# A change to a kernel

A Trainium2 kernel in Tile for eight cores. Each change is traced through the code before it is run; then its result is given, and at the end why.

## The inputs

From the reference program:

~~~python
kernel_name = 'mk_prb_d2_jaxref_r8_03e24e'
~~~

The reference program's inputs, by name, type and shape, before any split over the cores:

~~~text
L0_attn_x: bfloat16 [8, 256, 128]
L0_attn_Wq: bfloat16 [128, 128]
L0_attn_bq: bfloat16 [128]
L0_attn_Wk: bfloat16 [128, 128]
L0_attn_bk: bfloat16 [128]
L0_attn_Wv: bfloat16 [128, 128]
L0_attn_bv: bfloat16 [128]
L0_attn_Wo: bfloat16 [128, 128]
L0_attn_bo: bfloat16 [128]
L0_ffn_gate_w: bfloat16 [8, 128]
L0_ffn_experts_gate_up: bfloat16 [8, 352, 128]
L0_ffn_experts_down: bfloat16 [8, 128, 176]
L0_ffn_shared_gate_w: bfloat16 [352, 128]
L0_ffn_shared_up_w: bfloat16 [352, 128]
L0_ffn_shared_down_w: bfloat16 [128, 352]
L0_ffn_shared_expert_gate_w: bfloat16 [1, 128]
L1_attn_Wq: bfloat16 [128, 1024]
L1_attn_bq: bfloat16 [1024]
L1_attn_Wkv: bfloat16 [128, 256]
L1_attn_bkv: bfloat16 [256]
L1_attn_Wo: bfloat16 [1024, 128]
L1_ffn_wg_red: bfloat16 [16, 128]
L1_ffn_wg: bfloat16 [8, 16]
L1_ffn_w1: bfloat16 [8, 128, 512]
L1_ffn_b1: bfloat16 [8, 512]
L1_ffn_w2: bfloat16 [8, 512, 128]
L1_ffn_b2: bfloat16 [8, 128]
~~~

## The kernel

This version passes the check below.

~~~python
import math
from contextlib import ExitStack
import numpy as np
import concourse.bass as bass
from concourse import mybir
import ml_dtypes
AF = mybir.ActivationFunctionType
ALU = mybir.AluOpType
BF = mybir.dt.bfloat16
HF = mybir.dt.float16
F32 = mybir.dt.float32
I32 = mybir.dt.int32
AX = mybir.AxisListType
EN = mybir.EngineType
NEG = -1.0e30
CAP = 64
NDYN = 3
NS = (8 + NDYN) * CAP
def input_shard_spec():
    return {"L0_attn_x": (("core_a", "core_b", "hbm"), None, None)}
class _Table:
    def __init__(self):
        self.parts, self.at, self.n = [], {}, 0
    def add(self, name, a, kind="f16"):
        a = np.asarray(a, np.float32)
        full = np.zeros((128, a.shape[1]), np.float32)
        full[: a.shape[0]] = a
        if kind == "f16":
            bits = full.astype(np.float16).view(np.uint16)
        elif kind == "bf16":
            bits = full.astype(ml_dtypes.bfloat16).view(np.uint16)
        else:
            bits = full.view(np.uint16)
        self.at[name] = (self.n, bits.shape[1], kind)
        self.parts.append(bits)
        self.n += bits.shape[1]
        if self.n % 2:
            self.parts.append(np.zeros((128, 1), np.uint16))
            self.n += 1
    def array(self):
        return np.ascontiguousarray(np.concatenate(self.parts, 1)).view(np.float16)
    def views(self, tile):
        dts = {"f16": HF, "bf16": BF, "f32": F32}
        out = {}
        for k, (o, n, kind) in self.at.items():
            ap = tile[:, o:o + n]
            out[k] = ap if kind == "f16" else ap.bitcast(dts[kind])
        return out
def _tables():
    p = np.arange(128)
    ta = _Table()
    eye = np.eye(128, dtype=np.float32)
    ta.add("ident", eye)
    ta.add("nident", -eye)
    h = np.arange(16)
    i, j = h % 4, h // 4
    ta.add("hm", (p[:, None] // 8 == h), "f32")
    ta.add("aug", (p[:, None] == 32 * j + 8 * ((i + 1) % 4)), "f32")
    tb = _Table()
    q, k = p[:, None], p[None, :]
    tb.add("mask_qk", np.where(k <= q, 0.0, NEG), "bf16")
    tb.add("mask_kq", np.where(q <= k, 0.0, NEG), "bf16")
    tb.add("ones", np.ones((128, 128)))
    tb.add("triu", (q < k))
    pos = np.arange(256, dtype=np.float32)[:, None]
    inv = np.exp(-math.log(10000.0) * np.arange(0, 128, 2, dtype=np.float32) / 128).astype(np.float32)
    ang = pos * inv[None, :]
    pe = np.zeros((256, 128), np.float32)
    pe[:, 0::2] = np.sin(ang)
    pe[:, 1::2] = np.cos(ang)
    tb.add("peT", np.ascontiguousarray(pe.T))
    e = np.arange(8)
    tb.add("lte", (e[:, None] < e[None, :]))
    tb.add("lti", (e[:, None] <= e[None, :]))
    tb.add("lt64", 64.0 * (e[:, None] < e[None, :]))
    tb.add("eidx", e[:, None])
    tb.add("iota64", np.broadcast_to(64.0 * np.arange(1, 4), (128, 3)))
    tb.add("offs", np.concatenate([0.0 * e, 64.0 * e, 512.0 - 64.0 - 64.0 * e])[None, :])
    tb.add("rev", np.broadcast_to(8.0 - e, (128, 8)))
    tb.add("iotab", np.broadcast_to(np.array([0, 1, 2, 99]), (128, 4)))
    tb.add("slot", p[:, None] + 128.0 * np.arange(6)[None, :], "f32")
    tb.add("iota", np.broadcast_to(np.arange(NS), (128, NS)))
    return ta, tb
def kernel(tc, ins, outs):
    nc = tc.nc
    out = outs[0]
    V, S_, G, T = nc.vector, nc.scalar, nc.gpsimd, nc.tensor
    ta, tb = _tables()
    ta_d = nc.inline_tensor(ta.array(), name="ta")
    tb_d = nc.inline_tensor(tb.array(), name="tb")
    with (
        nc.allow_non_contiguous_dma(reason="small weights"),
        nc.allow_low_precision(reason="16-bit operands"),
        tc.sbuf_pool(name="w", bufs=1) as wp,
        tc.sbuf_pool(name="work", bufs=2) as kp,
        tc.psum_pool(name="ps_s", bufs=2) as ps_s,
        tc.psum_pool(name="ps_st", bufs=2) as ps_st,
        tc.psum_pool(name="ps_o", bufs=1) as ps_o,
        tc.psum_pool(name="ps_m", bufs=3) as ps_m,
        ExitStack() as stack,
    ):
        stack.enter_context(tc.manual_schedule(engines={EN.PE, EN.Activation, EN.DVE, EN.SP, EN.Pool}))
        cnt = [0]
        def sb(shape, dt=BF, name=None, pool=wp, **kw):
            cnt[0] += 1
            return pool.tile(list(shape), dt, name=name or f"t{cnt[0]}", **kw)
        def pm(shape, dt=F32, pool=ps_m, tag="m"):
            cnt[0] += 1
            return pool.tile(list(shape), dt, name=f"pm{cnt[0]}", tag=tag)
        def mm(o, l, r, start=False):
            T.matmul(o, l, r, start=start, stop=True, skip_group_check=True)
        def col(ap):
            return ap.rearrange("(o c) -> o c", o=1)
        x_in = sb([128, 2, 128], name="x_in")
        tat = sb([128, ta.n], HF, name="tat")
        w0 = sb([128, 4, 128], name="w0")
        rg = sb([9, 128], name="rg")
        rb = sb([2, 128], name="rb")
        rc_ = sb([11, 128], name="rc_")
        bo = sb([128, 128], name="bo")
        guT = sb([128, 2816], name="guT")
        suT = sb([128, 2, 352], name="suT")
        dS = sb([128, 3, 128], name="dS")
        nc.sync.dma_start(out=x_in[:], in_=ins["L0_attn_x"][0].rearrange("(p t) c -> p t c", t=2))
        nc.scalar.dma_start(out=tat[:], in_=ta_d[:])
        nc.sync.dma_start(out=w0[:, 1, :], in_=ins["L0_attn_Wk"][:, :])
        nc.scalar.dma_start(out=w0[:, 0, :], in_=ins["L0_attn_Wq"][:, :])
        nc.gpsimd.dma_start(out=rb[0:1, :], in_=col(ins["L0_attn_bq"]))
        nc.gpsimd.dma_start(out=rb[1:2, :], in_=col(ins["L0_attn_bk"]))
        nc.gpsimd.dma_start(out=rg[8:9, :], in_=ins["L0_ffn_shared_expert_gate_w"][:, :])
        G.memset(bo[:].bitcast(F32), 0.0)
        nc.gpsimd.dma_start(out=bo[0:1, :], in_=col(ins["L0_attn_bo"]))
        nc.sync.dma_start(out=rg[0:8, :], in_=ins["L0_ffn_gate_w"][:, :])
        S_.preload_act_table_set("silu_and_others")
        nc.sync.dma_start_transpose(out=guT[:], in_=ins["L0_ffn_experts_gate_up"].rearrange("e i h -> (e i) h"))
        nc.sync.dma_start(out=w0[:, 2, :], in_=ins["L0_attn_Wv"][:, :])
        for w, nm in enumerate(("shared_gate_w", "shared_up_w")):
            nc.sync.dma_start_transpose(out=suT[:, w, :], in_=ins["L0_ffn_" + nm][:, :])
        nc.sync.dma_start(out=w0[:, 3, :], in_=ins["L0_attn_Wo"][:, :])
        nc.sync.dma_start(out=rc_[0:2, :], in_=ins["L1_attn_bkv"].rearrange("(h d) -> h d", d=128))
        nc.sync.dma_start(out=rc_[2:3, :], in_=col(ins["L0_attn_bv"]))
        nc.sync.dma_start(out=rc_[3:11, :], in_=ins["L1_attn_bq"].rearrange("(h d) -> h d", d=128))
        dnr = ins["L0_ffn_experts_down"].rearrange("e h i -> (e h) i")
        dA = sb([128, 8, 128], name="dA")
        dB = sb([128, 7, 128], name="dB")
        dC = sb([128, 8, 128], name="dC")
        nc.sync.dma_start_transpose(out=dA[:].rearrange("p e h -> p (e h)"), in_=dnr[:, 0:128])
        A = ta.views(tat)
        ident, nident = A["ident"], A["nident"]
        eps = sb([128, 1], F32, name="eps")
        V.memset(eps[:], 1e-5)
        junk = sb([128, 256], HF, name="junk")
        V.memset(junk[:].bitcast(F32), 0.0)
        mhalf = sb([128, 2], F32, name="mhalf")
        V.memset(mhalf[:], -0.5)
        onesb = sb([128, 128], HF, name="onesb")
        V.memset(onesb[:], 1.0)
        mx = sb([128, 4, 2, 128], HF, name="mx")
        V.memset(mx[:].bitcast(F32), 0.0)
        v0 = sb([128, 2, 16, 9], HF, name="v0")
        V.memset(v0[:, :, :, 8:9], 1.0)
        obank = ps_o.tile([128, 512], F32, name="obank", tag="o")
        fill = [True]
        def warm(n, bank=None):
            for _ in range(n):
                if bank is None:
                    mm(obank[:, 384:512], junk[:, 0:128], junk[:, 128:256], start=fill[0])
                    fill[0] = False
                else:
                    mm(bank[:], junk[:, 0:128], junk[:, 128:256], start=True)
        warm(32)
        def stats(src, tag):
            st = sb([128, 2, 6], F32, name=f"st{tag}")
            mv = sb([128, 2, 2], F32, name=f"mv{tag}")
            for t in range(2):
                V.bn_stats(st[:, t, :], src[:, t, :])
            for t in range(2):
                V.bn_aggr(mv[:, t, :], st[:, t, :])
            return mv
        def normalise(src, mv, rs, tag, dst):
            xn = sb([128, 2, 128], HF, name=f"xn{tag}")
            for t in range(2):
                V.tensor_scalar(xn[:, t, :], src[:, t, :], mv[:, t, 0:1], rs[:, t:t + 1], ALU.subtract, ALU.mult)
            pt = pm([128, 2, 128], HF)
            for t in range(2):
                T.transpose(pt[:, t, :], xn[:, t, :], ident)
            V.tensor_copy(dst, pt[:])
            return xn
        mv0 = stats(x_in, "0")
        rs0 = sb([128, 2], F32, name="rs0")
        ve0 = sb([128, 2], F32, name="ve0")
        V.tensor_scalar(ve0[:], mv0[:, :, 1], 1e-5, None, ALU.add)
        G.tensor_tensor(rs0[:], ve0[:], mhalf[:], ALU.pow)
        xnT = sb([128, 256], HF, name="xnT")
        xn = normalise(x_in, mv0, rs0, "0", xnT[:].rearrange("c (t p) -> c t p", t=2))
        pgw = pm([128, 9])
        mm(pgw[:], rg[:], ident[0:9, 0:9], start=True)
        gwT = sb([128, 9], name="gwT")
        S_.copy(gwT[:], pgw[:])
        pb0 = pm([128, 2])
        mm(pb0[:], rb[:], ident[0:2, 0:2], start=True)
        b0 = sb([128, 2], F32, name="b0")
        S_.copy(b0[:], pb0[:])
        warm(4)
        hh = sb([128, 4, 12, CAP], HF, name="hh")
        pq = pm([128, 256])
        mm(pq[:], w0[:, 0, :], xnT[:], start=True)
        pk = pm([128, 256])
        mm(pk[:], w0[:, 1, :], xnT[:], start=True)
        qT0 = sb([128, 256], HF, name="qT0")
        kT0 = sb([128, 256], HF, name="kT0")
        kx = sb([128, 16, 256], HF, name="kx")
        V.tensor_scalar(qT0[:], pq[:], b0[:, 0:1], None, ALU.add)
        S_.activation(kT0[:], pk[:], AF.Identity, bias=b0[:, 1:2])
        pl = pm([128, 2, 9])
        for t in range(2):
            mm(pl[:, t, :], xnT[:, t * 128:(t + 1) * 128], gwT[:], start=(t == 0))
        warm(18)
        lg = sb([128, 2, 9], F32, name="lg")
        S_.copy(lg[:], pl[:])
        def mask_k(eng, i, j):
            h = 4 * j + i
            eng.tensor_scalar(kx[:, h, :], kT0[:], A["hm"][:, h:h + 1], A["aug"][:, h:h + 1], ALU.mult, ALU.add)
        heads = [(i, j) for i in range(4) for j in range(4)]
        for n in range(2):
            mask_k(V, *heads[n])
        for n in range(2, 16):
            mask_k(G, *heads[n])
        sc0 = 1.0 / math.sqrt(8.0)
        po = obank[:, 0:288].rearrange("p (t h d) -> p t h d", t=2, h=16)
        on = sb([128, 2, 16, 8], HF, name="on")
        qm = sb([128, 4, 256], HF, name="qm")
        def l0_s(i, j):
            pss = ps_s.tile([128, 2, 256], F32, name=f"s{i}{j}", tag="s")
            for qt in range(2):
                mm(pss[:, qt, :], qT0[:, qt * 128:(qt + 1) * 128], kx[:, 4 * j + i, :], start=(qt == 0))
            return pss
        def l0_m(i, j, pss):
            V.reduce_max(mx[:, i, :, 32 * j + 8 * ((i + 1) % 4)], pss[:], axis=AX.X)
        def l0_neg(i, on_act):
            pn = pm([128, 256])
            if on_act:
                mm(pn[:], ident, qT0[:], start=True)
            for qt in range(2):
                mm(pn[:, qt * 128:(qt + 1) * 128], mx[:, i, qt, :], nident, start=(not on_act and qt == 0))
            if on_act:
                S_.copy(qm[:, i, :], pn[:])
            else:
                V.tensor_tensor(qm[:, i, :], qT0[:], pn[:], ALU.add)
        pTs = {}
        po2 = []
        def l0_exp(i, j):
            pst = ps_st.tile([128, 2, 256], F32, name=f"st{i}{j}", tag="st")
            for kt in range(2):
                mm(pst[:, kt, :], kx[:, 4 * j + i, kt * 128:(kt + 1) * 128], qm[:, i, :], start=(kt == 0))
            pT = sb([128, 2, 256], name=f"pT{i}{j}", pool=kp, tag="pT", bufs=3)
            S_.activation(pT[:], pst[:], AF.Exp, scale=sc0)
            pTs[i, j] = pT
        def l0_pv(i, j):
            h = 4 * j + i
            if (i, j) == (3, 0):
                po2.append(pm([128, 2, 4, 9]))
            pT = pTs.pop((i, j))
            for qt in range(2):
                for kt in range(2):
                    o = po[:, qt, h, :] if i < 3 else po2[0][:, qt, j, :]
                    mm(o, pT[:, kt, qt * 128:(qt + 1) * 128], v0[:, kt, h, :],
                       start=(i in (0, 3) and j == 0 and qt == 0 and kt == 0))
        def l0_norm(lo, hi):
            n = hi - lo
            rec = sb([128, 2, 4, n], F32, name=f"rec{lo}")
            po5 = po.rearrange("p t (j i) d -> p t j i d", i=4)
            on5 = on[:].rearrange("p t (j i) d -> p t j i d", i=4)
            src = po5[:, :, :, lo:hi, :] if lo < 3 else po2[0][:].unsqueeze(3)
            V.reciprocal(rec[:], src[:, :, :, :, 8])
            for t in range(2):
                V.tensor_tensor(on5[:, t, :, lo:hi, :], src[:, t, :, :, 0:8],
                                rec[:, t].unsqueeze(3).to_broadcast([128, 4, n, 8]), ALU.mult)
        hT = sb([128, 15, 256], HF, name="hT")
        sg = sb([128, 15, 256], HF, name="sg")
        xw = sb([128, 9, 256], HF, name="xw")
        def up(o, which, c, src):
            if c < 8:
                e = c
                mm(o[:, :], guT[:, e * 352 + 176 * which:e * 352 + 176 * which + 128], src(e), start=True)
            elif c < 12:
                for s in range(2):
                    e = 2 * (c - 8) + s
                    f = e * 352 + 176 * which + 112
                    mm(o[64 * s:64 * s + 64, :], guT[:, f:f + 64], src(e), start=True)
            else:
                mm(o[:, :], suT[:, which, 112 * (c - 12):112 * (c - 12) + 128], src(8), start=True)
        PAIRS = [(0, 2), (2, 2), (4, 2), (6, 2), (8, 2), (10, 2), (12, 2), (14, 1)]
        def ffn_g(p):
            c, n = PAIRS[p]
            pg = pm([128, n, 256], pool=ps_st, tag="st")
            for s in range(n):
                up(pg[:, s, :], 0, c + s, lambda e: xnT[:])
            S_.activation(sg[:, c:c + n, :], pg[:], AF.Silu)
        def ffn_u(p):
            c, n = PAIRS[p]
            pu = pm([128, n, 256], pool=ps_s, tag="s")
            for s in range(n):
                up(pu[:, s, :], 1, c + s, lambda e: xw[:, e, :])
            V.tensor_tensor(hT[:, c:c + n, :], sg[:, c:c + n, :], pu[:], ALU.mult)
        def down(pa, p):
            c0, n = PAIRS[p]
            for c in range(c0, c0 + n):
                for t in range(2):
                    ts = slice(t * 128, (t + 1) * 128)
                    if c < 8:
                        l, r = hT[0:112, c, ts], dA[0:112, c, :]
                    elif c < 12:
                        l, r = hT[:, c, ts], dB[:, 2 * (c - 8), :]
                    else:
                        k = 112 if c < 14 else 128
                        l, r = hT[0:k, c, ts], dS[0:k, c - 12, :]
                    mm(pa[:, t, :], l, r)
        top = sb([128, 2, 8], F32, name="top")
        for t in range(2):
            V.max(top[:, t, :], lg[:, t, 0:8])
        ex = sb([128, 2, 9], F32, name="ex")
        V.tensor_copy(ex[:, :, 8:9], lg[:, :, 8:9])
        V.tensor_tensor(ex[:, :, 0:8], lg[:, :, 0:8], top[:, :, 0:1].to_broadcast([128, 2, 8]), ALU.subtract)
        th = sb([128, 2, 9], F32, name="th")
        S_.activation(th[:], ex[:], AF.Tanh, scale=0.5)
        msk = sb([128, 2, 8], F32, name="msk")
        V.tensor_tensor(msk[:], lg[:, :, 0:8], top[:, :, 1:2].to_broadcast([128, 2, 8]), ALU.is_ge)
        s00 = l0_s(0, 0)
        l0_m(0, 0, s00)
        num = sb([128, 2, 9], F32, name="num")
        V.tensor_scalar(num[:], th[:], 1.0, None, ALU.add)
        den = sb([128, 2, 8], F32, name="den")
        V.tensor_scalar(den[:], th[:, :, 0:8], -1.0, 1.0, ALU.mult, ALU.add)
        V.reciprocal(den[:], den[:])
        s01 = l0_s(0, 1)
        ffn_g(0)
        ffn_g(1)
        l0_m(0, 1, s01)
        ee = sb([128, 2, 8], F32, name="ee")
        V.tensor_tensor(ee[:], num[:, :, 0:8], den[:], ALU.mult)
        wt = sb([128, 2, 9], HF, name="wt")
        V.tensor_scalar(wt[:, :, 8:9], num[:, :, 8:9], 0.5, None, ALU.mult)
        ssum = sb([128, 2], F32, name="ssum")
        V.reduce_sum(ssum[:], ee[:], axis=AX.X)
        V.tensor_tensor(ee[:], ee[:], msk[:], ALU.mult)
        V.reciprocal(ssum[:], ssum[:])
        s02 = l0_s(0, 2)
        ffn_g(2)
        V.tensor_tensor(wt[:, :, 0:8], ee[:], ssum[:].unsqueeze(2).to_broadcast([128, 2, 8]), ALU.mult)
        l0_m(0, 2, s02)
        ffn_g(3)
        s03 = l0_s(0, 3)
        pwt = pm([9, 2, 128], HF)
        for t in range(2):
            T.transpose(pwt[:, t, :], wt[:, t, :], ident)
        wT = sb([9, 256], HF, name="wT")
        S_.copy(wT[:], pwt[:].rearrange("e t n -> e (t n)"))
        wd = tc.dram_tile([9, 256], HF, name="wd")
        wb = sb([128, 9, 256], HF, name="wb")
        nc.sync.dma_start(out=wd[:, :], in_=wT[:])
        for lo, hi in ((0, 3), (3, 9)):
            nc.sync.dma_start(out=wb[:, lo:hi, :], in_=wd[lo:hi, :].partition_broadcast(128))
        nc.sync.dma_start_transpose(out=dB[:].rearrange("p e h -> p (e h)"), in_=bass.AP(
            tensor=dnr.tensor, offset=dnr.offset + 112, ap=[[176, 896], [1, 128]]))
        nc.sync.dma_start_transpose(out=dC[:].rearrange("p e h -> p (e h)"), in_=dnr[:, 48:176])
        b1s = sb([128, 512], name="b1s")
        b2f = sb([128, 128], name="b2f")
        G.memset(b1s[:], 0.0)
        G.memset(b2f[:], 0.0)
        for e in range(9):
            G.tensor_tensor(xw[:, e, :], xnT[:], wb[:, e, :], ALU.mult)
        l0_m(0, 3, s03)
        ffn_g(4)
        s10 = l0_s(1, 0)
        l0_m(1, 0, s10)
        pv = pm([128, 2, 128])
        for t in range(2):
            mm(pv[:, t, :], xnT[:, t * 128:(t + 1) * 128], w0[:, 2, :], start=(t == 0))
        S_.copy(v0[:, :, :, 0:8], pv[:].rearrange("p t (h d) -> p t h d", d=8))
        ffn_g(5)
        s11 = l0_s(1, 1)
        l0_neg(0, False)
        l0_m(1, 1, s11)
        ffn_g(6)
        prc = pm([128, 11])
        mm(prc[:], rc_[:], ident[0:11, 0:11], start=True)
        bc = sb([128, 11], F32, name="bc")
        V.tensor_copy(bc[:], prc[:])
        bk1 = sb([128, 1], F32, name="bk1")
        G.tensor_scalar(bk1[:], bc[:, 0:1], 1.0 / math.sqrt(128.0), None, ALU.mult)
        bkv1, bq1 = bc[:, 0:2], bc[:, 3:11]
        bvh = sb([128, 1], HF, name="bvh")
        V.tensor_copy(bvh[:], prc[:, 2:3])
        s12 = l0_s(1, 2)
        l0_m(1, 2, s12)
        ffn_g(7)
        s13 = l0_s(1, 3)
        l0_m(1, 3, s13)
        S_.preload_act_table_set("natural_log_exp_and_others")
        wgr = sb([16, 128], name="wgr")
        nc.sync.dma_start(out=wgr[:], in_=ins["L1_ffn_wg_red"][:, :])
        wg = sb([8, 16], name="wg")
        nc.sync.dma_start(out=wg[:], in_=ins["L1_ffn_wg"][:, :])
        tbt = sb([128, tb.n], HF, name="tbt")
        nc.sync.dma_start(out=tbt[:], in_=tb_d[:])
        B = tb.views(tbt)
        wkv1 = sb([128, 256], name="wkv1")
        nc.sync.dma_start(out=wkv1[:], in_=ins["L1_attn_Wkv"][:, :])
        wq1 = sb([128, 1024], name="wq1")
        nc.sync.dma_start(out=wq1[:], in_=ins["L1_attn_Wq"][:, :])
        wo1 = sb([128, 8, 128], name="wo1")
        nc.sync.dma_start(out=wo1[:], in_=ins["L1_attn_Wo"].rearrange("(h d) e -> d h e", d=128))
        for j in range(3):
            nc.sync.dma_start_transpose(out=dS[:, j, :], in_=ins["L0_ffn_shared_down_w"][:, 112 * j:112 * j + 128])
        nc.sync.dma_start(out=b1s[0:8, :], in_=ins["L1_ffn_b1"][:, :])
        nc.sync.dma_start(out=b2f[0:8, :], in_=ins["L1_ffn_b2"][:, :])
        w1 = sb([128, 8, 512], name="w1")
        nc.sync.dma_start(out=w1[:], in_=ins["L1_ffn_w1"].rearrange("e c f -> c e f"))
        w2 = sb([128, 8, 4, 128], name="w2")
        nc.sync.dma_start(out=w2[:], in_=ins["L1_ffn_w2"].rearrange("e (p k) c -> p e k c", k=4))
        G.tensor_copy(dB[64:128, 0:7:2, :], dC[64:128, 1:8:2, :])
        P1 = sb([128, 8, 384], HF, name="P1")
        peq = sb([128, 8, 256], HF, name="peq")
        for h in range(8):
            G.tensor_scalar(peq[:, h, :], B["peT"], bq1[:, h:h + 1], None, ALU.add)
        oT1 = sb([128, 8, 256], HF, name="oT1")
        E64 = sb([128, 12, CAP], HF, name="E64")
        G.memset(E64[:], 0.0)
        G.tensor_copy(E64[0:8, 0:8, :], ident[0:8, 0:8].unsqueeze(2).to_broadcast([8, 8, CAP]))
        pa = pm([128, 2, 128])
        for t in range(2):
            mm(pa[:, t, :], ident, x_in[:, t, :], start=(t == 0))
            mm(pa[:, t, :], onesb[:], bo[:])
        l0_m(*heads[8], l0_s(*heads[8]))
        for n, (i, j) in enumerate(heads):
            if n == 0:
                l0_exp(i, j)
            if n < 7:
                l0_m(*heads[9 + n], l0_s(*heads[9 + n]))
            if n > 0:
                l0_exp(i, j)
            if n in (1, 5, 9):
                l0_neg(1 + n // 4, n < 9)
            if n == 2:
                for t in range(2):
                    mm(pa[:, t, :], bvh[:].to_broadcast([128, 128]), w0[:, 3, :])
            if 7 <= n < 15:
                ffn_u(n - 7)
            if n >= 9:
                down(pa, n - 9)
            if n > 1:
                l0_pv(*heads[n - 2])
            if n == 15:
                l0_norm(0, 3)
            if n == 6:
                wgf = sb([8, 16], F32, name="wgf")
                ss = sb([8, 1], F32, name="ss")
                V.tensor_tensor(wgf[:], wg[:], wg[:], ALU.mult)
                V.reduce_sum(ss[:], wgf[:], axis=AX.X)
                V.tensor_scalar(ss[:], ss[:], 1e-8, None, ALU.max)
            if n == 8:
                S_.activation(ss[:], ss[:], AF.Ln)
                S_.activation(ss[:], ss[:], AF.Exp, scale=-0.5)
                wgu = sb([8, 16], HF, name="wgu")
                V.tensor_scalar(wgu[:], wg[:], ss[:], None, ALU.mult)
            if n == 10:
                pgu = pm([16, 8])
                mm(pgu[:], wgu[:], ident[0:8, 0:8], start=True)
                wguT = sb([16, 8], HF, name="wguT")
                V.tensor_copy(wguT[:], pgu[:])
            if n == 12:
                pgm = pm([128, 8])
                mm(pgm[:], wgr[:], wguT[:], start=True)
                gm = sb([128, 8], HF, name="gm")
                V.tensor_copy(gm[:], pgm[:])
        l0_pv(*heads[14])
        down(pa, 7)
        l0_pv(*heads[15])
        l0_norm(3, 4)
        fb = pm([128, 128])
        warm(8, fb)
        pot = [pm([128, 128], HF, pool=(ps_s, ps_st)[t], tag=("s", "st")[t]) for t in range(2)]
        oT = [sb([128, 128], HF, name=f"oT{t}") for t in range(2)]
        for t in range(2):
            T.transpose(pot[t][:], on[:, t].rearrange("p h d -> p (h d)"), ident)
        S_.copy(oT[0][:], pot[0][:])
        V.tensor_copy(oT[1][:], pot[1][:])
        warm(3, fb)
        x1 = sb([128, 2, 128], F32, name="x1")
        st1 = sb([128, 2, 6], F32, name="st1")
        mv1 = sb([128, 2, 2], F32, name="mv1")
        xc = sb([128, 2, 128], HF, name="xc")
        dg = sb([128, 2, 128], HF, name="dg")
        for t in range(2):
            mm(pa[:, t, :], oT[t][:], w0[:, 3, :])
        for t in range(2):
            V.bn_stats(st1[:, t, :], pa[:, t, :])
        for t in range(2):
            V.bn_aggr(mv1[:, t, :], st1[:, t, :])
        for t in range(2):
            V.tensor_scalar(xc[:, t, :], pa[:, t, :], mv1[:, t, 0:1], None, ALU.subtract)
        warm(20, fb)
        rs1 = sb([128, 2], F32, name="rs1")
        ve1 = sb([128, 2], F32, name="ve1")
        S_.activation(ve1[:], mv1[:, :, 1], AF.Ln, bias=eps[:])
        S_.activation(rs1[:], ve1[:], AF.Exp, scale=-0.5)
        ynT = sb([128, 256], HF, name="ynT")
        yn = sb([128, 2, 128], HF, name="yn")
        V.tensor_scalar(dg[:, 0, :], ident, rs1[:, 0:1], None, ALU.mult)
        S_.mul(dg[:, 1, :], ident, rs1[:, 1:2])
        pyn = [pm([128, 128]), pm([128, 128], pool=ps_s, tag="s")]
        for t in range(2):
            mm(pyn[t][:], xc[:, t, :], dg[:, t, :], start=True)
        warm(4, fb)
        S_.copy(ynT[:, 0::2], pyn[0][:])
        V.tensor_copy(ynT[:, 1::2], pyn[1][:])
        for t in range(2):
            G.tensor_scalar(yn[:, t, :], xc[:, t, :], rs1[:, t:t + 1], None, ALU.mult)
        qT = sb([128, 8, 256], HF, name="qT")
        k1 = sb([128, 256], HF, name="k1")
        v1 = sb([128, 2, 128], HF, name="v1")
        sc1 = 1.0 / math.sqrt(128.0)
        def q_pair(h, on_act, pool=ps_m, tag="m"):
            pq1 = pm([128, 2, 256], pool=pool, tag=tag)
            for s in range(2):
                mm(pq1[:, s, :], wq1[:, (h + s) * 128:(h + s + 1) * 128], ynT[:], start=(s == 0))
            if on_act:
                mm(pq1[:], ident, peq[:, h:h + 2, :])
                S_.copy(qT[:, h:h + 2, :], pq1[:])
            else:
                V.tensor_tensor(qT[:, h:h + 2, :], peq[:, h:h + 2, :], pq1[:], ALU.add)
        GR = [(1, 0, 2), (1, 2, 2), (0, 0, 4), (1, 4, 2), (1, 6, 2), (0, 4, 4)]
        nm = sb([128, 16], F32, name="nm")
        rsum = sb([128, 16], F32, name="rsum")
        Pq = sb([128, 6, 512], HF, name="Pq")
        ss_ = {}
        def gcol(g):
            return sum(n for _, _, n in GR[:g])
        def scores(g):
            qt, h0, n = GR[g]
            w = 512 // n
            pool, tag = ((ps_s, "s"), (ps_st, "st"))[g % 2]
            pss = pm([128, n, w], pool=pool, tag=tag)
            for s in range(n):
                mm(pss[:, s, :], qT[:, h0 + s, qt * 128:qt * 128 + 128], k1[:, 0:w], start=(s == 0))
            mm(pss[:, :, w - 128:w], ident, B["mask_qk"].unsqueeze(1).to_broadcast([128, n, 128]))
            ss_[g] = pss
        def rowmax(g):
            c, n = gcol(g), GR[g][2]
            V.reduce_max(nm[:, c:c + n], ss_[g][:], axis=AX.X, negate=True)
        def expo(g):
            c, n = gcol(g), GR[g][2]
            w = 512 // n
            for s in range(n):
                S_.activation(Pq[:, g, s * w:(s + 1) * w], ss_[g][:, s, :], AF.Exp, bias=nm[:, c + s:c + s + 1],
                              accum_out=rsum[:, c + s:c + s + 1])
        def recip(g):
            c, n = gcol(g), GR[g][2]
            V.reciprocal(rsum[:, c:c + n], rsum[:, c:c + n])
        def scale(g, eng, rec=True):
            c, n = gcol(g), GR[g][2]
            w = 512 // n
            if eng is V and rec:
                recip(g)
            for s in range(n):
                p = Pq[:, g, s * w:(s + 1) * w]
                eng.tensor_scalar(p, p, rsum[:, c + s:c + s + 1], None, ALU.mult)
        pts = {}
        def turn(g):
            n = GR[g][2]
            w = 512 // n
            pt = pm([128, n, w], HF)
            for s in range(n):
                for kt in range(w // 128):
                    o = w - 128 * (kt + 1)
                    lo = s * w + kt * 128
                    T.transpose(pt[:, s, o:o + 128], Pq[:, g, lo:lo + 128], ident)
            pts[g] = pt
        def turned(g, on_act):
            qt, h0, n = GR[g]
            src = pts[g][:]
            if qt == 0:
                dst = P1[:, h0:h0 + 4, 128:256]
            else:
                base = P1[:, h0:h0 + 2, 0:128]
                dst = bass.AP(tensor=base.tensor, offset=base.offset, ap=[base.ap[0], [384, 2], [256, 2], [1, 128]])
                src = src.rearrange("p s (b q) -> p s b q", b=2)
            (S_.copy if on_act else V.tensor_copy)(dst, src)
        def l1_o(h, on_act):
            po1 = pm([128, 2, 256])
            for s in range(2):
                mm(po1[:, s, :], v1[:, 0, :], P1[:, h + s, 128:384], start=(s == 0))
            for s in range(2):
                mm(po1[:, s, 128:256], v1[:, 1, :], P1[:, h + s, 0:128])
            if on_act:
                S_.activation(oT1[:, h:h + 2, :], po1[:], AF.Identity, bias=bkv1[:, 1:2])
            else:
                V.tensor_scalar(oT1[:, h:h + 2, :], po1[:], bkv1[:, 1:2], None, ALU.add)
        acc = obank[:, 0:256].rearrange("p (t c) -> p t c", t=2)
        first = [True]
        def l1_proj(h):
            for t in range(2):
                mm(acc[:, t, :], oT1[:, h, t::2], wo1[:, h, :], start=first[0])
                first[0] = False
        xg = sb([128, NS], HF, name="xg")
        def gather(lo, hi, on_act=False):
            pxg = pm([128, hi - lo])
            for t in range(2):
                mm(pxg[:], yn[:, t, :], D[:, t, lo:hi], start=(t == 0))
            (S_.copy if on_act else V.tensor_copy)(xg[:, lo:hi], pxg[:])
        ups = {}
        def up_bias(b0_, n, k, pool, tag):
            ph = pm([128, n * CAP], pool=pool, tag=tag)
            mm(ph[:], b1s[:, k::4], E64f[:, b0_ * CAP:(b0_ + n) * CAP], start=True)
            ups[b0_, k] = ph
        def up_main(b0_, n, m, k):
            ph = ups[b0_, k]
            for b in range(b0_, b0_ + m):
                mm(ph[:, (b - b0_) * CAP:(b - b0_ + 1) * CAP], w1k(b, k), xg[:, b * CAP:(b + 1) * CAP])
            S_.activation(hh[:, k, b0_:b0_ + n, :].rearrange("p b s -> p (b s)"), ph[:], AF.Gelu)
        E64f = E64[:].rearrange("e b s -> e (b s)")
        pk1 = pm([128, 256])
        mm(pk1[:], wkv1[:, 0:128], ynT[:], start=True)
        mm(pk1[:], ident, B["peT"])
        S_.activation(k1[:], pk1[:], AF.Identity, bias=bk1[:], scale=sc1)
        pq1 = [pm([128, 2, 128], pool=(ps_m, ps_s)[t], tag="ms"[t]) for t in range(2)]
        for t in (1, 0):
            for h in range(2):
                mm(pq1[t][:, h, :], wq1[:, h * 128:(h + 1) * 128], ynT[:, 128 * t:128 * t + 128], start=(h == 0))
            if t == 1:
                V.tensor_tensor(qT[:, 0:2, 128:256], peq[:, 0:2, 128:256], pq1[1][:], ALU.add)
        mm(pq1[0][:], ident, peq[:, 0:2, 0:128])
        S_.copy(qT[:, 0:2, 0:128], pq1[0][:])
        S_.copy(x1[:], pa[:])
        q_pair(2, False, ps_st, "st")
        scores(0)
        pl1 = pm([128, 2, 8], pool=ps_s, tag="s")
        for t in range(2):
            mm(pl1[:, t, :], ynT[:, t::2], gm[:], start=(t == 0))
        rowmax(0)
        m1 = sb([128, 2], F32, name="m1")
        V.reduce_max(m1[:], pl1[:], axis=AX.X)
        scores(1)
        l1 = sb([128, 2, 8], F32, name="l1")
        V.tensor_tensor(l1[:], pl1[:], m1[:].unsqueeze(2).to_broadcast([128, 2, 8]), ALU.subtract)
        rowmax(1)
        rev = B["rev"].unsqueeze(1).to_broadcast([128, 2, 8])
        ohr = sb([128, 2, 8], HF, name="ohr")
        V.scalar_tensor_tensor(ohr[:], l1[:], 0.0, rev, ALU.is_ge, ALU.mult)
        expo(0)
        scores(2)
        q_pair(4, True)
        rowmax(2)
        om = sb([128, 2], HF, name="om")
        V.reduce_max(om[:], ohr[:], axis=AX.X)
        q_pair(6, False)
        oh = sb([128, 2, 8], HF, name="oh")
        V.tensor_tensor(oh[:], om[:].unsqueeze(2).to_broadcast([128, 2, 8]), rev, ALU.is_equal)
        recip(0)
        scale(0, G)
        expo(1)
        scores(3)
        pcn = pm([8, 1])
        for t in range(2):
            mm(pcn[:], oh[:, t, :], B["ones"][:, 0:1], start=(t == 0))
        rowmax(3)
        expo(2)
        cmp = sb([8, 3], HF, name="cmp")
        V.tensor_tensor(cmp[:], B["iota64"][0:8, :], pcn[:].to_broadcast([8, 3]), ALU.is_lt)
        scores(4)
        nb = sb([8, 1], HF, name="nb")
        V.reduce_sum(nb[:], cmp[:], axis=AX.X)
        rowmax(4)
        recip(1)
        scale(1, G)
        expo(3)
        scores(5)
        prk = pm([128, 2, 3, 8])
        for t in range(2):
            mm(prk[:, t], onesb[:], B["offs"], start=(t == 0))
            mm(prk[:, t, 0, :], B["triu"], oh[:, t, :])
        mm(prk[:, 1, 0, :], B["ones"], oh[:, 0, :])
        for t in range(2):
            mm(prk[:, t, 2, :], nb[:].to_broadcast([8, 128]), B["lt64"][0:8, :])
        pbs = pm([8, 2])
        mm(pbs[:, 0:1], B["lte"][0:8, :], nb[:], start=True)
        mm(pbs[:, 1:2], B["lti"][0:8, :], nb[:])
        warm(16)
        rowmax(5)
        expo(4)
        expo(5)
        px = sb([128, 2, 3, 8], F32, name="px")
        V.tensor_tensor(px[:], prk[:], oh[:].unsqueeze(2).to_broadcast([128, 2, 3, 8]), ALU.mult)
        pr = sb([128, 2, 3], F32, name="pr")
        V.reduce_sum(pr[:], px[:], axis=AX.X)
        ps = sb([128, 2], F32, name="ps")
        V.scalar_tensor_tensor(ps[:], pr[:, :, 0], 64.0, pr[:, :, 2], ALU.is_ge, ALU.mult)
        V.tensor_tensor(pr[:, :, 1], pr[:, :, 0], pr[:, :, 1], ALU.add)
        bs = sb([8, 2], F32, name="bs")
        V.tensor_copy(bs[:], pbs[:])
        V.tensor_tensor(ps[:], ps[:], pr[:, :, 1], ALU.add)
        Eg = sb([8, 4], HF, name="Eg")
        V.tensor_scalar(Eg[:], B["iotab"][0:8, :], bs[:, 0:1], None, ALU.is_ge)
        D = sb([128, 2, NS], HF, name="D")
        for t in range(2):
            V.tensor_scalar(D[:, t, :], B["iota"], ps[:, t:t + 1], None, ALU.is_equal)
        psh = sb([128, 2], HF, name="psh")
        V.tensor_copy(psh[:], ps[:])
        E = sb([8, 4], HF, name="E")
        V.scalar_tensor_tensor(E[:], B["iotab"][0:8, :], bs[:, 1:2], Eg[:], ALU.is_lt, ALU.mult)
        recip(2)
        scale(2, G)
        up_bias(0, 8, 0, ps_st, "st")
        warm(8)
        up_bias(0, 8, 1, ps_s, "s")
        e1 = sb([128, 2, 8], F32, name="e1")
        gather(0, 256)
        S_.activation(e1[:], l1[:], AF.Exp)
        S_.preload_act_table_set("gelu_and_others")
        gather(256, 512)
        ppb = pm([128, 2, 128])
        for t in range(2):
            mm(ppb[:, t, :], psh[:, t:t + 1].to_broadcast([128, 128]), ident, start=(t == 0))
        pei = pm([1, 4], pool=ps_s, tag="s")
        mm(pei[:], B["eidx"][0:8, :], E[:], start=True)
        ei = sb([1, 4], I32, name="ei")
        V.tensor_copy(ei[:], pei[:])
        V.tensor_copy(E64[0:8, 8:12, :], E[:].unsqueeze(2).to_broadcast([8, 4, CAP]))
        pbc = sb([128, 256], HF, name="pbc")
        V.tensor_copy(pbc[:], ppb[:].rearrange("p t n -> p (t n)"))
        up_bias(0, 8, 2, ps_st, "st")
        w1d = sb([128, NDYN, 512], name="w1d")
        w2d = sb([128, NDYN, 4, 128], name="w2d")
        for b in range(NDYN):
            e = nc.sync.value_load(ei[0:1, b:b + 1], min_val=0, max_val=7)
            nc.sync.dma_start(out=w1d[:, b, :], in_=ins["L1_ffn_w1"][bass.ds(e, 1)].rearrange("o c f -> c (o f)"))
            nc.sync.dma_start(out=w2d[:, b], in_=ins["L1_ffn_w2"][bass.ds(e, 1)].rearrange("o (p k) c -> p (o k) c", k=4))
        def w1k(b, k):
            return w1[:, b, k::4] if b < 8 else w1d[:, b - 8, k::4]
        def w2k(b, k):
            return w2[:, b, k, :] if b < 8 else w2d[:, b - 8, k, :]
        y = sb([128, 6, 128], HF, name="y")
        DT = sb([128, 6, 256], HF, name="DT")
        def ffn1_bias(py, b0_, n):
            for j in range(n // 2):
                lo = (b0_ + 2 * j) * CAP
                mm(py[:, j, :], E64f[:, lo:lo + 128], b2f[:], start=(j == 0))
        def ffn1_down(py, b0_, m, k):
            for b in range(b0_, b0_ + m):
                h = 64 * (b % 2)
                mm(py[h:h + 64, (b - b0_) // 2, :], hh[:, k, b, :], w2k(b, k))
        def slots(j):
            return G.tensor_scalar(DT[:, j, :], pbc[:], B["slot"][:, j:j + 1], None, ALU.is_equal)
        s1 = sb([128, 2], F32, name="s1")
        sc = sb([128, 2], F32, name="sc")
        for g in (3, 4):
            recip(g)
        scale(4, G)
        for j in range(6):
            hold = slots(j)
        up_main(0, 8, 8, 0)
        turn(0)
        scale(3, V, False)
        turned(0, False)
        up_main(0, 8, 8, 1)
        pv1 = pm([128, 2, 128])
        for t in range(2):
            mm(pv1[:, t, :], ynT[:, 128 * t:128 * t + 128], wkv1[:, 128:256], start=(t == 0))
        V.tensor_copy(v1[:], pv1[:])
        up_main(0, 8, 8, 2)
        up_bias(0, 8, 3, ps_s, "s")
        turn(2)
        up_main(0, 8, 8, 3)
        turned(2, False)
        pyA = pm([128, 4, 128], pool=ps_st, tag="st")
        ffn1_bias(pyA, 0, 8)
        turn(1)
        turned(1, False)
        scale(5, V)
        gather(512, NS)
        for k in range(3):
            ffn1_down(pyA, 0, 8, k)
        turn(3)
        turned(3, False)
        l1_o(0, True)
        turn(4)
        turned(4, False)
        ups2 = []
        for j in range(2):
            pool, tag = ((ps_s, "s"), (ps_st, "st"))[j]
            ph = pm([128, 2, 4 * CAP], pool=pool, tag=tag)
            for i in range(2):
                mm(ph[:, i, :], b1s[:, 2 * j + i::4], E64f[:, 8 * CAP:12 * CAP], start=(i == 0))
            ups2.append(ph)
        ffn1_down(pyA, 0, 8, 3)
        l1_o(2, True)
        turn(5)
        turned(5, False)
        V.tensor_copy(y[:, 0:4, :], pyA[:])
        def over_main(j):
            ph = ups2[j]
            for i in range(2):
                for b in range(8, 8 + NDYN):
                    mm(ph[:, i, (b - 8) * CAP:(b - 7) * CAP], w1k(b, 2 * j + i), xg[:, b * CAP:(b + 1) * CAP])
            S_.activation(hh[:, 2 * j:2 * j + 2, 8:12, :].rearrange("p k b s -> p k (b s)"), ph[:], AF.Gelu)
        over_main(0)
        for h in range(2):
            l1_proj(h)
        over_main(1)
        l1_o(4, False)
        for h in range(2, 4):
            l1_proj(h)
        l1_o(6, True)
        pyB = pm([128, 2, 128], pool=ps_s, tag="s")
        ffn1_bias(pyB, 8, 4)
        for h in range(4, 6):
            l1_proj(h)
        V.reduce_sum(s1[:], e1[:], axis=AX.X)
        V.reciprocal(sc[:], s1[:])
        pcb = [pm([128, 128]) for t in range(2)]
        for k in range(4):
            ffn1_down(pyB, 8, NDYN, k)
        for t in range(2):
            for j in range(4):
                mm(pcb[t][:], DT[:, j, t * 128:(t + 1) * 128], y[:, j, :], start=(j == 0))
        for h in range(6, 8):
            l1_proj(h)
        xs = sb([128, 2, 128], F32, name="xs")
        V.tensor_tensor(xs[:], acc[:], x1[:], ALU.add)
        S_.copy(y[:, 4:6, :], pyB[:])
        mine = sb([128, 2, 128], name="mine")
        for t in range(2):
            for j in range(4, 6):
                mm(pcb[t][:], DT[:, j, t * 128:(t + 1) * 128], y[:, j, :])
        for t in range(2):
            V.scalar_tensor_tensor(mine[:, t, :], pcb[t][:], sc[:, t:t + 1], xs[:, t, :], ALU.mult, ALU.add)
        stack.close()
        tc.hold_ready_signals([list(range(8))], behind=hold.ins)
        ev = [sb([64, 8, 256], name=f"every{i}") for i in range(2)]
        mi = mine[:].rearrange("p t c -> p (t c)")
        with tc.collective(replica_groups=[list(range(8))], shared_outs=[e[:] for e in ev], sems=2) as co:
            for i in range(2):
                co.remote_dma_broadcast_einops(ev[i][:], mi[64 * i:64 * i + 64], remote_sem=co.sems[i],
                                               repeat="R p f -> S p R f")
            for i in range(2):
                co.wait_inc(co.sems[i], 16, acquire=[ev[i][:]])
        for i in range(2):
            nc.sync.dma_start(out=out[:, 128 * i:128 * i + 128, :].rearrange("r (p t) c -> p r (t c)", t=2), in_=ev[i][:])
~~~

## The check

Each version is built for the chip and then run in the instruction-level simulator with its race detector on. The run must end, and the outputs must be finite and agree with the reference within bounds. A version can fail by a data race, a semaphore race, a deadlock, NaN or inf, wrong values, a read of memory that it has not written, or a refusal by the build. The simulator fills memory that was never written with NaN and refuses most reads of bytes that still belong to an earlier tile. Tile gives a tile its slot at its first write; tiles of one tag take their slots in the order in which the code first writes them, while other ready work may be reordered; a deadlock over slots is found when the kernel is built.

## Change 1, to the kernel above

~~~diff
--- before.py
+++ after.py
@@ -425,6 +425,8 @@
         for h in range(8):
             G.tensor_scalar(peq[:, h, :], B["peT"], bq1[:, h:h + 1], None, ALU.add)
         oT1 = sb([128, 8, 256], HF, name="oT1")
+        ohT = sb([128, 256], HF, name="ohT")
+        G.memset(ohT[:], 0.0)
         E64 = sb([128, 12, CAP], HF, name="E64")
         G.memset(E64[:], 0.0)
         G.tensor_copy(E64[0:8, 0:8, :], ident[0:8, 0:8].unsqueeze(2).to_broadcast([8, 8, CAP]))
@@ -650,7 +652,6 @@
         V.scalar_tensor_tensor(ohr[:], l1[:], 0.0, rev, ALU.is_ge, ALU.mult)
         expo(0)
         scores(2)
-        q_pair(4, True)
         rowmax(2)
         om = sb([128, 2], HF, name="om")
         V.reduce_max(om[:], ohr[:], axis=AX.X)
@@ -660,6 +661,7 @@
         recip(0)
         scale(0, G)
         expo(1)
+        q_pair(4, True)
         scores(3)
         pcn = pm([8, 1])
         for t in range(2):
@@ -713,43 +715,31 @@
         scale(2, G)
         up_bias(0, 8, 0, ps_st, "st")
         warm(8)
+        pto = obank[:, 256:384].bitcast(HF)
+        for t in range(2):
+            T.transpose(pto[0:8, t * 128:t * 128 + 128], oh[:, t, :], ident)
+        turn(0)
         up_bias(0, 8, 1, ps_s, "s")
         e1 = sb([128, 2, 8], F32, name="e1")
         gather(0, 256)
         S_.activation(e1[:], l1[:], AF.Exp)
         S_.preload_act_table_set("gelu_and_others")
         gather(256, 512)
-        ppb = pm([128, 2, 128])
-        for t in range(2):
-            mm(ppb[:, t, :], psh[:, t:t + 1].to_broadcast([128, 128]), ident, start=(t == 0))
-        pei = pm([1, 4], pool=ps_s, tag="s")
-        mm(pei[:], B["eidx"][0:8, :], E[:], start=True)
-        ei = sb([1, 4], I32, name="ei")
-        V.tensor_copy(ei[:], pei[:])
         V.tensor_copy(E64[0:8, 8:12, :], E[:].unsqueeze(2).to_broadcast([8, 4, CAP]))
-        pbc = sb([128, 256], HF, name="pbc")
-        V.tensor_copy(pbc[:], ppb[:].rearrange("p t n -> p (t n)"))
         up_bias(0, 8, 2, ps_st, "st")
+        up_bias(0, 8, 3, ps_s, "s")
         w1d = sb([128, NDYN, 512], name="w1d")
         w2d = sb([128, NDYN, 4, 128], name="w2d")
-        for b in range(NDYN):
-            e = nc.sync.value_load(ei[0:1, b:b + 1], min_val=0, max_val=7)
-            nc.sync.dma_start(out=w1d[:, b, :], in_=ins["L1_ffn_w1"][bass.ds(e, 1)].rearrange("o c f -> c (o f)"))
-            nc.sync.dma_start(out=w2d[:, b], in_=ins["L1_ffn_w2"][bass.ds(e, 1)].rearrange("o (p k) c -> p (o k) c", k=4))
         def w1k(b, k):
             return w1[:, b, k::4] if b < 8 else w1d[:, b - 8, k::4]
         def w2k(b, k):
             return w2[:, b, k, :] if b < 8 else w2d[:, b - 8, k, :]
         y = sb([128, 6, 128], HF, name="y")
         DT = sb([128, 6, 256], HF, name="DT")
-        def ffn1_bias(py, b0_, n):
-            for j in range(n // 2):
-                lo = (b0_ + 2 * j) * CAP
-                mm(py[:, j, :], E64f[:, lo:lo + 128], b2f[:], start=(j == 0))
         def ffn1_down(py, b0_, m, k):
             for b in range(b0_, b0_ + m):
                 h = 64 * (b % 2)
-                mm(py[h:h + 64, (b - b0_) // 2, :], hh[:, k, b, :], w2k(b, k))
+                mm(py[h:h + 64, (b - b0_) // 2, :], hh[:, k, b, :], w2k(b, k), start=(k == 0 and b < b0_ + 2))
         def slots(j):
             return G.tensor_scalar(DT[:, j, :], pbc[:], B["slot"][:, j:j + 1], None, ALU.is_equal)
         s1 = sb([128, 2], F32, name="s1")
@@ -757,10 +747,25 @@
         for g in (3, 4):
             recip(g)
         scale(4, G)
+        up_main(0, 8, 8, 0)
+        ppb = pm([128, 2, 128])
+        for t in range(2):
+            mm(ppb[:, t, :], psh[:, t:t + 1].to_broadcast([128, 128]), ident, start=(t == 0))
+        pei = pm([1, 4])
+        mm(pei[:], B["eidx"][0:8, :], E[:], start=True)
+        ei = sb([1, 4], I32, name="ei")
+        V.tensor_copy(ei[:], pei[:])
+        pbc = sb([128, 256], HF, name="pbc")
+        V.tensor_copy(pbc[:], ppb[:].rearrange("p t n -> p (t n)"))
+        es = [nc.sync.value_load(ei[0:1, b:b + 1], min_val=0, max_val=7) for b in range(NDYN)]
+        for src, dst, n in ((ins["L1_ffn_w1"], w1d, 1), (ins["L1_ffn_w2"], w2d, 2)):
+            for b in range(NDYN):
+                if n == 1:
+                    nc.sync.dma_start(out=w1d[:, b, :], in_=src[bass.ds(es[b], 1)].rearrange("o c f -> c (o f)"))
+                else:
+                    nc.sync.dma_start(out=w2d[:, b], in_=src[bass.ds(es[b], 1)].rearrange("o (p k) c -> p (o k) c", k=4))
         for j in range(6):
             hold = slots(j)
-        up_main(0, 8, 8, 0)
-        turn(0)
         scale(3, V, False)
         turned(0, False)
         up_main(0, 8, 8, 1)
@@ -769,31 +774,29 @@
             mm(pv1[:, t, :], ynT[:, 128 * t:128 * t + 128], wkv1[:, 128:256], start=(t == 0))
         V.tensor_copy(v1[:], pv1[:])
         up_main(0, 8, 8, 2)
-        up_bias(0, 8, 3, ps_s, "s")
         turn(2)
         up_main(0, 8, 8, 3)
         turned(2, False)
         pyA = pm([128, 4, 128], pool=ps_st, tag="st")
-        ffn1_bias(pyA, 0, 8)
         turn(1)
         turned(1, False)
         scale(5, V)
         gather(512, NS)
-        for k in range(3):
+        for k in range(4):
             ffn1_down(pyA, 0, 8, k)
         turn(3)
         turned(3, False)
         l1_o(0, True)
         turn(4)
         turned(4, False)
+        V.tensor_copy(ohT[0:8, :], pto[0:8, :])
         ups2 = []
         for j in range(2):
             pool, tag = ((ps_s, "s"), (ps_st, "st"))[j]
-            ph = pm([128, 2, 4 * CAP], pool=pool, tag=tag)
+            ph = pm([128, 2, NDYN * CAP], pool=pool, tag=tag)
             for i in range(2):
-                mm(ph[:, i, :], b1s[:, 2 * j + i::4], E64f[:, 8 * CAP:12 * CAP], start=(i == 0))
+                mm(ph[:, i, :], b1s[:, 2 * j + i::4], E64f[:, 8 * CAP:NS], start=(i == 0))
             ups2.append(ph)
-        ffn1_down(pyA, 0, 8, 3)
         l1_o(2, True)
         turn(5)
         turned(5, False)
@@ -803,7 +806,7 @@
             for i in range(2):
                 for b in range(8, 8 + NDYN):
                     mm(ph[:, i, (b - 8) * CAP:(b - 7) * CAP], w1k(b, 2 * j + i), xg[:, b * CAP:(b + 1) * CAP])
-            S_.activation(hh[:, 2 * j:2 * j + 2, 8:12, :].rearrange("p k b s -> p k (b s)"), ph[:], AF.Gelu)
+            S_.activation(hh[:, 2 * j:2 * j + 2, 8:11, :].rearrange("p k b s -> p k (b s)"), ph[:], AF.Gelu)
         over_main(0)
         for h in range(2):
             l1_proj(h)
@@ -813,7 +816,6 @@
             l1_proj(h)
         l1_o(6, True)
         pyB = pm([128, 2, 128], pool=ps_s, tag="s")
-        ffn1_bias(pyB, 8, 4)
         for h in range(4, 6):
             l1_proj(h)
         V.reduce_sum(s1[:], e1[:], axis=AX.X)
@@ -821,11 +823,12 @@
         pcb = [pm([128, 128]) for t in range(2)]
         for k in range(4):
             ffn1_down(pyB, 8, NDYN, k)
+        for h in range(6, 8):
+            l1_proj(h)
         for t in range(2):
             for j in range(4):
                 mm(pcb[t][:], DT[:, j, t * 128:(t + 1) * 128], y[:, j, :], start=(j == 0))
-        for h in range(6, 8):
-            l1_proj(h)
+            mm(pcb[t][:], ohT[:, t * 128:(t + 1) * 128], b2f[:])
         xs = sb([128, 2, 128], F32, name="xs")
         V.tensor_tensor(xs[:], acc[:], x1[:], ALU.add)
         S_.copy(y[:, 4:6, :], pyB[:])
~~~

### Trace

1. The diff, in order.
 - `ohT` [128,256] HF in pool `w`, zeroed on G.
 - `q_pair(4, True)` (tag m) moves after `expo(1)`.
 - `pto`, columns 256:384 of `obank` seen as 256 HF columns, takes two transposes of `oh`. `turn(0)` (tag m) moves up.
 - `ppb`, `pei`, `ei`, `pbc` and the dynamic loads move behind `up_main(0,8,8,0)`. `pei` goes from tag s to m. `up_bias(0,8,3)` (tag s) moves up.
 - `ffn1_bias` goes. `ffn1_down` gains `start=(k == 0 and b < b0_ + 2)`.
 - All four k of pyA run together. `ohT` is filled from `pto`.
 - The overflow `ph` shrinks to [128,2,192], and its Gelu output to blocks 8:11.
 - The bias call on `pyB` is removed. `l1_proj` 6 and 7 move before the `pcb` loop. A matmul of `ohT` with `b2f` is added to each `pcb`.

2. Does the later `q_pair(4)` starve a score? `scores(2)` is GR (0,0,4), heads 0-3. Heads 4 and 5 are first needed by `scores(3)`, (1,4,2), which follows `q_pair(4)`. Its ACT copy waits behind `expo(1)`, which needs only `rowmax(1)`. No cycle.

3. Is `pto` safe in `obank`? Its bytes are fp32 columns 256:384. `po` used 0:288, last read by `l0_norm(0, 3)` far earlier, and Tile tracks that reuse. `warm` writes 384:512. `acc` takes 0:256, disjoint from `pto`. Each transpose puts [8,128] HF at unit step, starting on a 4-byte boundary with even length, so the pairs land correctly. The Trainium skill's PSUM page says such a transpose clears the bank's written bits but not the data, so the t=1 transpose leaves t=0's values alone. The `warm` products are zero and never read. `V.tensor_copy(ohT[0:8, :], pto[0:8, :])` precedes the first `l1_proj` in the code. Both transposes have written all 8x256 elements it reads. Closed.

4. Can tag m (three slots) lock? `pa` was held across many m tiles in the passing part, so slots come from a free pool rather than in rotation. After `turn(0)` the pt tile is held until `turned(0)`. The two `gather` tiles take the other slots, and each is freed by its V copy. `ppb` and `pei` then take those two, freed by the `pbc` and `ei` copies on V, which precede `turned(0)`. None of those copies needs pt. `pv1` follows `turned(0)`. At `turn(0)` itself, `pcn`, `prk` and `pbs` have V readers earlier in the queue. No cycle.

5. Tags s and st, two slots each. st: bias 0 and bias 2. s: bias 1 and bias 3, after `expo(4)` frees `scores(4)`. `pyA` (st) waits for `up_main` 0 on ACT; `ups2[0]` (s) for `up_main` 1; `ups2[1]` (st) for `up_main` 2; `pyB` (s) for `up_main` 3 or `over_main(0)`. Every release is earlier in the code. Closed.

6. The moved dynamic path: `pbc` is written before `slots(0)`, `ei` before `value_load`, and `w1d` and `w2d` before `over_main` and the last downs. `E` and `psh` exist from earlier. `hold` is still the last `slots`, index 5. Closed.

7. Overflow up: `ph` [128,2,192], 1536 bytes, fits one bank. `E64f[:, 512:704]` is 192 wide. `hh[..., 8:11, :]` flattens to 192. i=0 starts the bank; i=1 finds clear bits and overwrites. Consistent.

8. Do the new start flags cover `pyA`? k=0, b=0 writes partitions 0:64, column block 0, with start; b=1 writes 64:128, block 0, with start. By the same skill page, start clears the whole 2 KiB bank on the written quadrants only, so these two do not disturb each other. b=2 writes 0:64 block 1 and finds its bits clear, so it overwrites; b=7, the last, writes 64:128 block 3. k=1..3 add. All 128x512 elements are written before `V.tensor_copy(y[:, 0:4, :], pyA[:])`. Closed.

9. Does the same loop cover `pyB` [128,2,128]? The call is `ffn1_down(pyB, 8, NDYN, k)` with NDYN = 3, so b = 8, 9, 10.
 - b=8: h=0, block 0, start.
 - b=9: h=64, block 0, start.
 - b=10: h=0, block (10-8)//2 = 1, no start, overwrites.
 - b=11 does not occur, for any k.
 So `pyB[64:128, 1, :]` gets no write. Before the change `ffn1_bias(pyB, 8, 4)` ran j=0 and 1 with 128 output partitions each and wrote that quarter; that call is gone.

10. Does anything read the quarter? `S_.copy(y[:, 4:6, :], pyB[:])` is unchanged and reads all 128 partitions of both blocks, the unwritten 64x128 quarter included. No memset of `pyB` appears. Start clears bits, not data, and b=9's start writes only block 0. The bank behind tag s was used by up-projection tiles before, so these bytes belong to an earlier tile. The simulator refuses that read. `DT` being zero for those slots is no help: the copy comes before the final `pcb` matmuls.

11. The rest: `ohT` is HF and `b2f` BF, both 16-bit in SBUF. G zeroes all 128 partitions of `ohT` and V fills 0:8. `pcb[t]` was started at j=0, so the new matmul adds b2 of the token's expert, which equals the former bias per slot. Growth is 512 bytes per partition.

12. Weighing: the slot tags, the written bits of `pyA` and the new bias route hold. The copy of `pyB` reads a quarter that no instruction wrote, on every schedule, and before any output is formed. The forecast is a refused read of bytes still holding an earlier tile's data.

Verdict before the run: it reads memory that it has not written, or goes out of bounds (chance of passing: 4 in 100).

### Result

The version read memory that it had not written, or went out of bounds.

~~~text
concourse.bass_interp.WorkerFailure: Worker process crashed during simulation: 1 (exit code 1), 2 (exit code 1), 3 (exit code 1), 4 (exit code 1), 5 (exit code 1), 6 (exit code 1), 7 (exit code 1), 8 (exit code 1)
Worker 1 raised RuntimeError: Attempt to read data for psum tensor pm209_1233 (id: 111) accessed memory that's potentially conflicting with
- pm184_1004 (line 109, id: 94)
(The other workers' errors are in this exception's `raised`, and on stderr.)
~~~

## Trying a fix

Steps 9 and 10 found it: `pm209` is `pyB`, 25 names after `pm184`, the `up_bias(0, 8, 3, ps_s, "s")` tile. The repair tried here writes finite values into `pyB[64:128, 1, :]`; a zero product from `junk` does so without restoring the bias.

~~~diff
--- before.py
+++ after.py
@@ -824,4 +824,5 @@
         for k in range(4):
             ffn1_down(pyB, 8, NDYN, k)
+        mm(pyB[64:128, 1, :], junk[:, 0:64], junk[:, 128:256])
         for h in range(6, 8):
             l1_proj(h)
~~~

The start of b=9 clears the written bits of the upper quadrants, so the added matmul overwrites the missing 64x128 quarter with zeros before `S_.copy` reads it. It touches no other bytes, needs no slot and sets no start flag. `y` is then finite where `DT` is zero. The remaining risk is a second fault in the values, in the `pto` route or the start flags, which the refused read hid; the trace makes that unlikely. Chance of passing: 90 in 100.

The patched version passed the check.

The patched version passed, which bears out the unwritten quarter and shows no second fault behind it; it was not run on a chip. The added matmul cures the fault: every byte that the copy reads is now written. It costs one more matmul and gives up no part of the change. Copying only the written parts, with the rest of `y` zeroed beforehand, would be another place to mend.

## Why change 1 failed

The check states the rule: the simulator refuses most reads of bytes that still belong to an earlier tile, and this copy is one of them. A copy of a whole PSUM tile therefore needs writers that cover the whole tile, whatever later multiplies the copied values by zero. In the first kernel `ffn1_bias(pyB, 8, 4)` gave that cover, with two matmuls of 128 output partitions each, one for each column block.

On a chip the copy would take stale data into `y`. The slots there are 704 to 767, and `ps` stays below `NS` = 704 in a valid packing, so `DT` is zero; finite stale values vanish, NaN or inf would not. Not run: unclear.

The trace in hindsight. The forecast was right, and steps 9 and 10 decided it.

Step 10 says "The bank behind tag s was used by up-projection tiles before". The count of names in the try bears this out: `pyB` took the slot that step 5 names first, the one freed by `up_main` 3.

Since the run reached the simulator, the result settles that the build found no slot deadlock, the doubt of steps 2, 4 and 5. Steps 3, 8 and 11 gain support from the patched version, which passes with `pto`, the start flags and the new bias route as the change wrote them.

To carry over. When a write that covered a whole PSUM tile is removed, list the partitions and columns that the remaining partial writes cover, with the real block count, and compare them with what is later read from the tile; an odd number of 64-row blocks leaves half of the last column block unwritten, here a quarter of the tile.
